# A change to a kernel

A Trainium2 kernel in raw Bass. Each change is traced through the code before it is run; then its result is given, and at the end why.

## The inputs

From the reference program:

~~~python
kernel_name = 'mk_audio_tower_d1_tok_audfeat4096_r4_a85da6'
~~~

The reference program's inputs, by name, type and shape:

~~~text
x: float32 [32, 750, 320]
L0_tok_w1: float32 [1024, 2560]
L0_tok_w2: float32 [1024, 512]
L0_tok_ln_pre_w: float32 [2560]
L0_tok_ln_post_w: float32 [1024]
L0_attn_wq_a: float32 [256, 1024]
L0_attn_q_a_ln_w: float32 [256]
L0_attn_wq_b: float32 [4096, 256]
L0_attn_wkv_a: float32 [128, 1024]
L0_attn_kv_a_ln_w: float32 [64]
L0_attn_wkv_b: float32 [6144, 64]
L0_attn_wo: float32 [1024, 4096]
L0_ffn_base_W: float32 [1024, 1024]
L0_ffn_base_b: float32 [1024]
L0_ffn_router_W: float32 [15, 1024]
L0_ffn_router_b: float32 [15]
L0_ffn_A: float32 [8, 16, 1024]
L0_ffn_B: float32 [8, 1024, 16]
L0_ffn_expert_map: int32 [15]
~~~

## The kernel

This version passes the check below. Parts that the changes do not touch are left out, as marked.

~~~python
# ... lines 1 to 3 stand in the diff
import concourse.bass as bass
from concourse import mybir
F32 = mybir.dt.float32
F32R = mybir.dt.float32r
BF16 = mybir.dt.bfloat16
I32 = mybir.dt.int32
ALU = mybir.AluOpType
ACT = mybir.ActivationFunctionType
AX = mybir.AxisListType
P = 128
BATCH, SEQ = 32, 94
TOK = BATCH * SEQ
TILES = -(-TOK // P)
TOKP = TILES * P
# ... lines 18 to 24 left out
PAIRS = NH // 2
NOPE, VD = 64, 128
GROUPS, GB = 8, 4
GT = GB * SEQ
EXP, RANK = 8, 16
NR = 2 * EXP - 1
# ... lines 31 to 36 left out
def stage(k, m, d, unroll, n):
# ... lines 38 to 40 left out
    if isinstance(k, int) and not 0 <= item < n:
        return None
    return item, place, body
def first(item, n):
    return isinstance(item, int) and item < n
def run_steps(eng, n, depth, unroll, body, last=0, at=None):
# ... lines 47 to 50 left out
    head = {} if at is None else {"head_slot": {eng.engine: at}}
    with eng.bass.Fori(peel, n // unroll - last, engines=[eng.engine], **head) as k:
# ... lines 53 to 59 left out
class Link:
    def __init__(self, eng, sem, per_step):
        self.eng, self.sem, self.per_step = eng, sem, per_step
# ... lines 63 to 65 left out
    def __call__(self, ins):
        self.n += 1
        ins.then_inc(self.sem, 1)
        self.eng.wait_ge(self.sem, self.base + self.n)
    def settle(self):
        self.n += 1
        self.eng.sem_inc(self.sem, 1)
    def fill(self):
        left = self.per_step - self.n
        assert left >= 0, self.n
        if left:
            self.eng.sem_inc(self.sem, left)
def newton(nc, link, w, y, t):
    link(nc.vector.scalar_tensor_tensor(t, y, y, w, ALU.mult, ALU.mult))
    link(nc.vector.scalar_tensor_tensor(y, t, 1.5, y, ALU.add, ALU.mult))
def inv_sqrt(nc, link, v, w, y, t):
# ... lines 82 to 84 left out
    link(nc.vector.tensor_scalar(yi, yi, -1, 0x5F3759DF, ALU.mult, ALU.add))
    for _ in range(3):
        newton(nc, link, w, y, t)
INV_SQRT_LINKS = 8
class Memory:
# ... lines 90 to 93 left out
    def sb(self, name, shape, dt=F32):
        return self.ctx.enter_context(self.nc.sbuf_tensor(f"{self.name}_{name}", shape, dt))
    def ps(self, name, shape, dt=F32):
        return self.ctx.enter_context(self.nc.psum_tensor(f"{self.name}_{name}", shape, dt))
    def sem(self, name):
        s = self.nc.alloc_semaphore(f"{self.name}_{name}")
        self.given.append(s)
        return s
# ... lines 102 to 104 left out
    def stored(self, name, n):
        return [Memory.whole.enter_context(self.nc.semaphore(f"{self.name}_{name}{i}")) for i in range(n)]
    def sems(self, name, n):
        return [self.sem(f"{name}{i}") for i in range(n)]
class Splitter:
    RING = 4
    MOST = 8
    def __init__(self, nc):
        self.nc = nc
        mem = Memory(nc, Memory.whole, "split")
        self.loaded = mem.sems("loaded", self.MOST)
        self.hi_done = mem.sem("hi_done")
        self.lo_done = mem.sem("lo_done")
# ... lines 118 to 121 left out
        part.of, part.raw, part.sources = self, raw, sources
        part.before, part.loads, part.ring = self.done, list(self.loads), len(raw)
# ... lines 124 to 128 left out
class WeightPieces:
    def into(self, parts):
        self.parts = parts
    def load(self, sp, n):
        split = self.before + n - self.ring + 1
        if split > 0:
            sp.wait_ge(self.of.lo_done, split)
        sp.dma_start(self.at(n), self.sources[n]).then_inc(self.of.loaded[n % self.ring], 16)
    def at(self, n):
        return self.raw[n % self.ring][:, 0:self.sources[n].shape[-1]]
    def split_hi(self, act, n):
        hi, _, factor = self.parts[n]
        r = self.ring
        act.wait_ge(self.of.loaded[n % r], self.loads[n % r] + 16 * (n // r + 1))
        by = {} if factor is None else {"scale": factor}
        self.of.nc.scalar.activation(hi, self.at(n), ACT.Copy, **by).then_inc(self.of.hi_done, 1)
    def split_lo(self, dve, n):
        hi, lo, factor = self.parts[n]
        nc = self.of.nc
        dve.wait_ge(self.of.hi_done, self.before + n + 1)
        if factor is None:
            ins = nc.vector.tensor_tensor(lo, self.at(n), hi, ALU.subtract)
        else:
            ins = nc.vector.scalar_tensor_tensor(lo, self.at(n), factor, hi, ALU.mult, ALU.subtract)
        ins.then_inc(self.of.lo_done, 1)
    def wait(self, eng, n):
        eng.wait_ge(self.of.lo_done, self.before + n + 1)
# ... lines 156 to 167 left out
    for _ in range(3):
# ... lines 169 to 175 left out
        self.op_b = ALU.subtract if minus_b else ALU.add
LOW, HIGH = 0, 1
SET, NEG, ADD, SUB_, FROM = "set", "neg", "add", "sub", "from"
SEVEN = [
# ... lines 180 to 187 left out
class Slots:
    def __init__(self, n):
        self.n, self.at = n, []
    def take(self, owner):
        self.at.append(owner)
        return len(self.at) - 1
    def slot(self, k):
        return k % self.n
    def uses(self, k):
        return k // self.n + 1
    def before(self, k):
        return self.at[k - self.n] if k >= self.n else None
def tok_up(nc, d, ident):
    KH = KIN // 2
    PAIR = 3
    NI = len(SEVEN)
    STEPS = NI * PAIR * KH
    MB = 4
    W = 502
    NS, NT, NR, NWR = KH + 2, 5, 6, 6
    with ExitStack() as ctx:
        mem = Memory(nc, ctx, "up")
# ... lines 210 to 214 left out
        raw = [mem.sb(f"raw{i}", [P, W]) for i in range(NR)]
        both = [mem.sb(f"both{i}", [P, W]) for i in range(2)]
# ... lines 217 to 221 left out
        zero = mem.sb("zero", [P, 4, TOKP - TOK])
# ... lines 223 to 226 left out
        w_in = mem.sems("w_in", NWR)
# ... lines 228 to 232 left out
        hi_done = mem.sem("hi_done")
        lo_done = mem.sem("lo_done")
# ... lines 235 to 238 left out
        sum_done = mem.sem("sum_done")
# ... lines 240 to 242 left out
        taken = mem.sem("taken")
# ... lines 244 to 316 left out
        def _(sp):
            def load_weights(q):
                p, kk = SEVEN[q // KH], q % KH
                for k, (mh, kh) in zip(w_of[q], p.a):
                    old = w_slots.before(k)
                    if old is not None:
                        sp.wait_ge(s_lo_done, old + 1)
                    sp.dma_start(w_raw[w_slots.slot(k)][:],
                                 d["w1"][:, KH * kh + kk, HID * mh:HID * mh + HID]).then_inc(w_in[w_slots.slot(k)], 16)
            def load_x(s):
                i, pr, kk = place(s)
                for k, (kh, nh) in zip(x_of[s], SEVEN[i].b):
                    old = raws.before(k)
                    if old is not None:
                        if is_sum(old):
                            sp.wait_ge(both_done, nth_sum[old] + 1)
                        else:
                            sp.wait_ge(lo_done, old + 1)
                        if old in squared:
                            sp.wait_ge(sq_done, squared.index(old) + 1)
                    sp.dma_start(raw[raws.slot(k)][:, 0:width(pr)],
                                 d["x_f"][:, KH * kh + kk, cols(pr, nh)]).then_inc(raw_in[raws.slot(k)], 16)
# ... lines 339 to 356 left out
            sp.dma_start(d["g_t"][:, :, TOK:TOKP], zero[:]).then_inc(g_stored, 16)
# ... lines 358 to 363 left out
        def _(pool):
            def weights_sum(q):
                a, b = (w_raw[w_slots.slot(k)] for k in w_of[q])
                pool.wait_ge(scaled, 2 * nth_w_sum[q] + 2)
                nc.gpsimd.tensor_tensor(a[:], a[:], b[:], SEVEN[q // KH].op_a).then_inc(sum_done, 1)
            nc.gpsimd.memset(ones[:], 1.0).then_inc(ones_set, 1)
            nc.gpsimd.memset(zero[:], 0.0).then_inc(zero_set, 1)
            for s in range(STEPS):
                i, pr, kk = place(s)
                w = width(pr)
                if is_sum(s):
                    n = nth_sum[s]
                    for k in x_of[s]:
                        pool.wait_ge(raw_in[raws.slot(k)], 16 * raws.uses(k))
                    if n >= 2:
                        pool.wait_ge(lo_done, sums[n - 2] + 1)
                    a, b = (raw[raws.slot(k)][:, 0:w] for k in x_of[s])
                    nc.gpsimd.tensor_tensor(both[n % 2][:, 0:w], a, b, SEVEN[i].op_b).then_inc(both_done, 1)
                if s in sums_at:
                    weights_sum(sums_at[s])
                if s in by_pool:
                    nh = SEVEN[i].b[0][1]
# ... lines 386 to 392 left out
                    nc.gpsimd.tensor_tensor(acc, acc, sq[sq_of[s]][:, 0:w], ALU.add).then_inc(sq_pooled, 1)
        @block.scalar
        def _(act):
            act.wait_ge(fac_in, 16)
            def first_piece(q):
                p, kk = SEVEN[q // KH], q % KH
                for k, (mh, kh) in zip(w_of[q], p.a):
                    act.wait_ge(w_in[w_slots.slot(k)], 16 * w_slots.uses(k))
# ... lines 401 to 403 left out
                    else:
                        dst, sem = w_raw[w_slots.slot(k)], scaled
# ... lines 406 to 412 left out
            def second_piece(q):
                if len(SEVEN[q // KH].a) == 2:
                    act.wait_ge(sum_done, nth_w_sum[q] + 1)
                    free_slot(q)
                    nc.scalar.activation(s_hi[q % NS][:], w_raw[w_slots.slot(w_of[q][0])][:], ACT.Copy).then_inc(s_hi_done, 1)
            first_piece(0)
            for s in range(STEPS):
# ... lines 420 to 426 left out
                else:
                    k = x_of[s][0]
                    act.wait_ge(raw_in[raws.slot(k)], 16 * raws.uses(k))
# ... lines 430 to 432 left out
                nc.scalar.activation(t_hi[s % NT][:, 0:w], src, ACT.Copy).then_inc(hi_done, 1)
                if s in squared:
                    nh = SEVEN[i].b[0][1]
                    k = x_of[s][0]
                    act.wait_ge(raw_in[raws.slot(k)], 16 * raws.uses(k))
                    if s in first_in:
                        dst = ssq[:, cols(pr, nh)]
                    else:
                        dst = sq[sq_of[s]][:, 0:w]
                        if adders.index(s) >= 2:
                            old = adders[adders.index(s) - 2]
                            if old in by_dve:
                                act.wait_ge(sq_added, by_dve.index(old) + 1)
                            else:
                                act.wait_ge(sq_pooled, by_pool.index(old) + 1)
                    nc.scalar.activation(dst, raw[raws.slot(k)][:, 0:w], ACT.Square).then_inc(sq_done, 1)
# ... lines 449 to 451 left out
                if g in RATE_AT and kk == 4:
                    for n, c in enumerate(RATE_AT[g]):
# ... lines 454 to 456 left out
                        nc.scalar.activation(ssq[:, a:a + 3 * SUB], bank[:, 0:3 * SUB], ACT.Copy).then_inc(rate_taken, 1)
                        nc.scalar.activation(ssq[:, a + 3 * SUB:a + wc], bank[:, 7 * SUB - wc:4 * SUB],
                                             ACT.Copy).then_inc(rate_taken, 1)
# ... lines 460 to 464 left out
        def _(dve):
# ... lines 466 to 480 left out
            def take(g, m):
                i, pr = g // PAIR, g % PAIR
                w = width(pr)
                dve.wait_ge(used, KH * g + KH)
                src = ps[g % 2][m][:, 0:w]
                for mh, nh, how in SEVEN[i].into:
                    c = c_t[:, MB * mh + m, cols(pr, nh)]
                    if how != SET and how != NEG:
                        dve.wait_ge(taken, 4 * (g - PAIR) + m + 1)
                    if how == SET:
                        ins = nc.vector.tensor_copy(c, src)
                    elif how == NEG:
                        ins = nc.vector.tensor_scalar(c, src, -1.0, None, ALU.mult)
                    elif how == FROM:
                        ins = nc.vector.tensor_tensor(c, c_t[:, MB * 0 + m, cols(pr, nh)], src, ALU.subtract)
                    else:
                        ins = nc.vector.tensor_tensor(c, c, src, ALU.add)
                ins.then_inc(taken, 1)
# ... lines 499 to 506 left out
            for s in range(STEPS):
# ... lines 508 to 512 left out
                dve.wait_ge(hi_done, s + 1)
# ... lines 514 to 517 left out
                nc.vector.tensor_tensor(t_lo[s % NT][:, 0:w], src, t_hi[s % NT][:, 0:w], ALU.subtract).then_inc(lo_done, 1)
                if s in by_dve:
                    n = by_dve.index(s)
                    nh = SEVEN[i].b[0][1]
# ... lines 522 to 565 left out
        def _(pe):
# ... lines 567 to 606 left out
def tok_down(nc, d, split, ring, ident, qn_hi, qn_lo, k_t, ow, ox):
    W = QR + KR + RO
    with ExitStack() as ctx:
        mem = Memory(nc, ctx, "down")
# ... lines 611 to 701 left out
        U = 6
# ... lines 703 to 705 left out
        def fold(k, m, at=D_F):
# ... lines 707 to 714 left out
        def _(sp):
            def body(k, m):
# ... lines 717 to 734 left out
                if s is not None:
                    p, b, turn = s
# ... lines 737 to 747 left out
        def _(pool):
# ... lines 749 to 751 left out
            def body(k, m):
                s = fold(k, m)
                if s is not None:
                    p, b, turn = s
                    pool.wait_ge(fold_in[b], 96 * turn + 96)
                    if not first(p, 2):
                        pool.wait_ge(wq_stored[b], 16 * turn)
# ... lines 759 to 765 left out
                if s is not None:
                    p, b, turn = s
# ... lines 768 to 771 left out
                if s is not None:
# ... lines 773 to 791 left out
                    nc.gpsimd.tensor_tensor(qk[b][:, QR + KR:W], by_cos[:], by_sin[:], ALU.add).then_inc(key_done, 1)
                s = fold(k, m)
                if s is not None:
                    p, b, turn = s
# ... lines 796 to 803 left out
        def _(act):
# ... lines 805 to 814 left out
            def fold_hi():
                for j in range(4):
# ... lines 817 to 819 left out
                    nc.scalar.activation(wga_hi[:, j, :], ps_a[j % 2][:, 0:W], ACT.Copy).then_inc(wga_hi_done, 1)
            def fold_half(f, n):
                p, b, turn = f
                act.wait_ge(f_made, 3 * p + 2 + n)
                if n == 0 and not first(p, 2):
                    act.wait_ge(wv_stored[b], 16 * turn)
                nc.scalar.activation(wv_out[b][:, 512 * n:512 * n + 512], ps_f[:], ACT.Copy).then_inc(f_out, 1)
            def body(k, m):
                s = stage(k, m, 0, U, TILES)
                if s is not None:
# ... lines 830 to 833 left out
                    nc.scalar.activation(g_hi[u][:], g_raw[u % 2][:], ACT.Copy).then_inc(ghi_done, 1)
# ... lines 835 to 838 left out
                if f is not None:
                    p, b, turn = f
# ... lines 841 to 843 left out
                    if not first(p, 2):
                        act.wait_ge(wq_stored[b], 16 * turn)
# ... lines 846 to 867 left out
                if s is not None:
# ... lines 869 to 871 left out
                    nc.scalar.activation(y[b], z[:], ACT.Copy, scale=vec[b][:, 1:2]).then_inc(y_done, 1)
# ... lines 873 to 896 left out
                if s is not None:
# ... lines 898 to 900 left out
                    nc.scalar.activation(qn_hi[:, :, cols], ps_d[:, 0:2 * P].rearrange("p (c n) -> p c n", c=2),
                                         ACT.Copy).then_inc(qhi_done, 1)
                    nc.scalar.activation(k_t[:, cols], ps_d[:, 2 * P:3 * P], ACT.Copy).then_inc(qhi_done, 1)
            run_steps(act, TILES, DEPTH, U, body)
        @block.vector
        def _(dve):
            link = Link(dve, link_sem, 19)
            def centre():
                dve.wait_ge(mean_made, 1)
                for n in range(KM):
                    nc.vector.tensor_tensor(wa[:, n, :], wa[:, n, :], ps_d[:, 0:W], ALU.subtract).then_inc(centred, 1)
            def fold_lo():
                for j in range(4):
                    dve.wait_ge(wga_hi_done, j + 1)
                    nc.vector.tensor_tensor(wga_lo[:, j, :], ps_a[j % 2][:, 0:W], wga_hi[:, j, :],
                                            ALU.subtract).then_inc(wga_lo_done, 1)
            def body(k, m):
                s = stage(k, m, 0, U, TILES)
                if s is not None:
                    t, u, kb = s
                    dve.wait_ge(ghi_done, t + 1)
                    nc.vector.tensor_tensor(g_lo[u][:], g_raw[u % 2][:], g_hi[u][:],
                                            ALU.subtract).then_inc(glo_done, 1)
# ... lines 924 to 929 left out
                if s is not None:
# ... lines 931 to 952 left out
                    nc.vector.tensor_scalar(v[:, 6:7], v[:, 3:4], LN_EPS, None, ALU.add).then_inc(yvar_done, 1)
# ... lines 954 to 984 left out
                if s is not None:
# ... lines 986 to 988 left out
                    nc.vector.tensor_tensor(qn_lo[:, :, cols], ps_d[:, 0:2 * P].rearrange("p (c n) -> p c n", c=2),
                                            qn_hi[:, :, cols], ALU.subtract).then_inc(qlo_done, 1)
# ... lines 991 to 996 left out
        def _(pe):
            def fold_q(f, h):
                p, b, turn = f
                if h == 0:
                    pe.wait_ge(fold_in[b], 96 * turn + 96)
# ... lines 1002 to 1011 left out
            def fold_v(f, n):
                p, b, turn = f
# ... lines 1014 to 1088 left out
def attention(nc, d, ow, ox, ident, qn_hi, qn_lo, k_t):
    with ExitStack() as ctx:
        mem = Memory(nc, ctx, "attn")
        cos = mem.sb("cos", [P, GT])
        sin = mem.sb("sin", [P, GT])
        k_tb = mem.sb("k_tb", [P, TOK])
        v = mem.sb("v", [P, BATCH, KR])
        mask = mem.sb("mask", [P, SEQ])
# ... lines 1097 to 1107 left out
        total = [mem.sb(f"total{i}", [P, 8]) for i in range(2)]
        share = [mem.sb(f"share{i}", [P, 8]) for i in range(2)]
        NPR = 4
        NPT = 4
        prob = [mem.sb(f"prob{i}", [P, 2, GT]) for i in range(NPR)]
        prob_t = [mem.sb(f"prob_t{i}", [P, 2, GT]) for i in range(NPT)]
        o_t = [mem.sb(f"o_t{i}", [P, GT]) for i in range(2)]
        zero = mem.sb("zero", [P, PAIRS, TOKP - TOK])
# ... lines 1116 to 1120 left out
        ps_v = [ps_s[:, 0, :], ps_s[:, 1, :], ps_t[:, 0, :], ps_t[:, 1, :]]
        w_in = mem.sems("w_in", 2)
# ... lines 1123 to 1131 left out
        scored = mem.sem("scored")
        masked = mem.sem("masked")
        top_done = mem.sem("top_done")
        bias_done = mem.sem("bias_done")
        exp_done = mem.sem("exp_done")
        share_done = mem.sem("share_done")
        prob_done = mem.sem("prob_done")
        turned = mem.sem("turned")
        prob_t_done = mem.sem("prob_t_done")
        weighed = mem.sem("weighed")
# ... lines 1142 to 1147 stand in the diff
        keys_done = mem.sem("keys_done")
        pad_stored = mem.stored("pad_stored", 1)[0]
        block = ctx.enter_context(nc.Block())
        N = PAIRS * GROUPS
        U = 2 * GROUPS
        D_S, D_N, D_T, D_O = 1, 2, 4, 8
        D_V = (7, 6)
        DEPTH = D_O
        PREP = 4
        def weights_of(k, m, at):
            if m % GROUPS != at:
# ... lines 1159 to 1165 stand in the diff
        def _(sp):
# ... lines 1167 to 1177 stand in the diff
                    if not first(p, 2):
                        sp.wait_ge(w_lo_done, 2 * p - 2)
                    sp.dma_start(w_raw[w][:], d["wq_pair"][p]).then_inc(w_in[w], 16)
                s = stage(k, m, D_O, U, N)
                if s is not None:
                    j, u, kb = s
                    g = u % GROUPS
# ... lines 1185 to 1195 stand in the diff
        def _(pe):
            for b in range(BATCH):
                last = nc.tensor.transpose(ps_v[b // 8][0:SEQ, KR * (b % 8):KR * (b % 8) + KR],
                                           k_t[0:KR, SEQ * b:SEQ * b + SEQ], ident[0:KR, 0:KR])
                if b % 8 == 7:
                    last.then_inc(v_made, 1)
            def body(k, m):
                s = stage(k, m, 0, U, N)
                if s is not None:
                    j, u, kb = s
# ... lines 1206 to 1218 left out
                s = stage(k, m, D_S, U, N)
                if s is not None:
# ... lines 1221 to 1224 left out
                    else:
                        pe.wait_ge(v_done, 4)
                        pe.wait_ge(keys_done, 2)
# ... lines 1228 to 1230 left out
                    for h, (q, keys) in enumerate(((q_a[u % 2], k_t), (q_b[u % 2], k_tb))):
                        for b in range(GB):
                            at = GT * g + SEQ * b
                            last = nc.tensor.matmul(ps_s[0:SEQ, h, SEQ * b:SEQ * b + SEQ], q[:, SEQ * b:SEQ * b + SEQ],
                                                    keys[:, at:at + SEQ], start=True, stop=True)
                    last.then_inc(scored, 1)
                s = stage(k, m, D_T, U, N)
                if s is not None:
# ... lines 1239 to 1242 left out
                    for h in range(2):
                        for b in range(GB):
                            part = slice(SEQ * b, SEQ * b + SEQ)
                            last = nc.tensor.transpose(ps_t[0:SEQ, h, part], prob[u % NPR][0:SEQ, h, part],
                                                       ident[0:SEQ, 0:SEQ])
                    last.then_inc(turned, 1)
                for back in D_V if m % 2 == 1 else ():
                    s = stage(k, m, back, U, N)
                    if s is not None:
                        j, u, kb = s
                        g = u % GROUPS
                        pe.wait_ge(prob_t_done, j + 1)
                        if not first(j, 2):
                            pe.wait_ge(o_done, j - 1)
                        for b in range(GB):
                            for h in range(2):
                                last = nc.tensor.matmul(ps_o[u % 2][64 * h:64 * h + 64, SEQ * b:SEQ * b + SEQ],
                                                        v[0:96, GB * g + b, :],
                                                        prob_t[u % NPT][0:96, h, SEQ * b:SEQ * b + SEQ],
                                                        start=True, stop=True)
                        last.then_inc(weighed, 1)
# ... lines 1264 to 1275 stand in the diff
            def body(k, m):
                s = stage(k, m, 0, U, N)
                if s is not None:
                    j, u, kb = s
                    act.wait_ge(latent_made, j + 1)
                    if not first(j, 2):
# ... lines 1282 to 1287 stand in the diff
                            p, w, kb = s
                            if c == 0:
                                act.wait_ge(w_in[w], 16 * kb + 16)
                                if not first(p, 2):
                                    act.wait_ge(latent_made, GROUPS * (p - 1))
                            nc.scalar.activation(w_hi[w][:, c, :], w_raw[w][:, c, :], ACT.Copy).then_inc(w_hi_done, 1)
                s = stage(k, m, D_T, U, N)
                if s is not None:
                    j, u, kb = s
                    act.wait_ge(turned, j + 1)
                    if not first(j, NPT):
                        act.wait_ge(weighed, j - NPT + 1)
                    nc.scalar.activation(prob_t[u % NPT][0:SEQ, :, :], ps_t[0:SEQ, :, 0:GT],
                                         ACT.Copy).then_inc(prob_t_done, 1)
                s = stage(k, m, D_S, U, N)
                if s is not None:
                    j, u, kb = s
                    act.wait_ge(bias_done, j + 1)
                    for h in range(2):
                        for b in range(GB):
                            n = GB * h + b
                            part = slice(SEQ * b, SEQ * b + SEQ)
                            last = nc.scalar.activation(prob[u % NPR][0:SEQ, h, part], prob[u % NPR][0:SEQ, h, part], ACT.Exp,
# ... lines 1311 to 1335 stand in the diff
                    j, u, kb = s
                    dve.wait_ge(rope_made, j + 1)
                    if not first(j, 1):
                        dve.wait_ge(rope_a_done, j)
# ... lines 1340 to 1345 stand in the diff
                            p, w, kb = s
                            split(w, p, c)
                s = stage(k, m, D_O, U, N)
                if s is not None:
                    j, u, kb = s
                    dve.wait_ge(weighed, j + 1)
                    if not first(j, 2):
                        dve.wait_ge(o_stored[u % 2], 16 * bodied(0, kb, u, 2))
                    nc.vector.tensor_copy(o_t[u % 2][:], ps_o[u % 2][:, 0:GT]).then_inc(o_done, 1)
                s = stage(k, m, D_S, U, N)
                if s is not None:
# ... lines 1357 to 1360 left out
                    p4 = prob[u % NPR][0:SEQ, :, :].rearrange("p h (b k) -> p h b k", b=GB)
                    nc.vector.tensor_tensor(p4, ps_s[0:SEQ, :, 0:GT].rearrange("p h (b k) -> p h b k", b=GB),
                                            mask[0:SEQ, :].unsqueeze(1).unsqueeze(1).broadcast_to((SEQ, 2, GB, SEQ)),
                                            ALU.add).then_inc(masked, 1)
                s = stage(k, m, 0, U, N)
                if s is not None:
# ... lines 1367 to 1370 left out
                    nc.vector.tensor_tensor(q_b[u % 2][0:64, :], by_cos[0:64, :], by_sin[0:64, :],
                                            ALU.add).then_inc(rope_b_done, 1)
                s = stage(k, m, D_S, U, N)
                if s is not None:
                    j, u, kb = s
                    p4 = prob[u % NPR][0:SEQ, :, :].rearrange("p h (b k) -> p h b k", b=GB)
                    dve.wait_ge(masked, j + 1)
                    nc.vector.tensor_reduce(top[0:SEQ, :].rearrange("p (h b) -> p h b", h=2), p4, AX.X,
                                            ALU.max).then_inc(top_done, 1)
                    dve.wait_ge(top_done, j + 1)
                    if not first(j, 2):
                        dve.wait_ge(exp_done, j - 1)
                    nc.vector.tensor_scalar(bias[u % 2][0:SEQ, :], top[0:SEQ, :], -SCALE, None,
                                            ALU.mult).then_inc(bias_done, 1)
                s = stage(k, m, D_N, U, N)
                if s is not None:
                    j, u, kb = s
                    dve.wait_ge(exp_done, j + 1)
# ... lines 1389 to 1400 stand in the diff
                s = stage(k, m, 0, U, N)
                if s is not None:
                    j, u, kb = s
                    pool.wait_ge(swap_done, j + 1)
                    if not first(j, 1):
                        pool.wait_ge(rope_b_done, j)
                    nc.gpsimd.tensor_tensor(by_sin[:], swapped[:], sin[:], ALU.mult).then_inc(sin_done, 1)
                    pool.wait_ge(sin_done, j + 1)
                    if not first(j, 2):
                        pool.wait_ge(scored, j - 1)
                    nc.gpsimd.tensor_tensor(q_a[u % 2][64:P, :], by_cos[64:P, :], by_sin[64:P, :],
                                            ALU.add).then_inc(rope_a_done, 1)
                s = stage(k, m, D_N, U, N)
                if s is not None:
                    j, u, kb = s
                    pool.wait_ge(share_done, j + 1)
                    pool.wait_ge(rope_a_done, min(j + D_N + 1, N) if isinstance(j, int) else j + D_N + 1)
# ... lines 1418 to 1425 stand in the diff
    SLOTS, EARLY, KB = 14, 8, 8
    def __init__(self, nc, mem, ring, source):
        self.nc, self.source = nc, source
        self.raw = [r[:, 512 * i:512 * i + 512] for r in ring for i in range(2)]
        self.first_hi = mem.sb("s_hi", [P, self.EARLY, 512], F32R)
        self.first_lo = mem.sb("s_lo", [P, self.EARLY, 512], F32R)
        self.hi = [self.first_hi[:, i, :] for i in range(self.EARLY)]
        self.lo = [self.first_lo[:, i, :] for i in range(self.EARLY)]
        self.w_in = mem.sems("w_in", len(self.raw))
        self.sum_done = mem.sem("sum_done")
# ... lines 1436 to 1464 stand in the diff
            self.nc.gpsimd.tensor_tensor(self.at(q), self.at(q), self.at(q, 1),
                                         OUT_SEVEN[q // self.KB].op_b).then_inc(self.sum_done, 1)
    def split_hi(self, act, q):
        if q in self.sums:
            act.wait_ge(self.sum_done, self.sums.index(q) + 1)
        else:
            self.landed(act, q)
        old = q - self.SLOTS
        if old >= 0:
            act.wait_ge(self.used, 24 * (old // self.KB) + 22 + old % self.KB // 4 + 1)
        self.nc.scalar.activation(self.hi[self.slot(q)], self.at(q), ACT.Copy).then_inc(self.hi_done, 1)
    def split_lo(self, dve, q):
        dve.wait_ge(self.hi_done, q + 1)
        self.nc.vector.tensor_tensor(self.lo[self.slot(q)], self.at(q), self.hi[self.slot(q)],
                                     ALU.subtract).then_inc(self.lo_done, 1)
    def wait(self, pe, q):
        pe.wait_ge(self.lo_done, q + 1)
class OutRaw:
    SLOTS, PAIR = 8, TILES // 2
    def __init__(self, nc, mem, source):
        self.nc, self.source = nc, source
        self.all = mem.sb("raw", [P, self.SLOTS, 512])
        self.raw = [self.all[:, i, :].rearrange("p (k n) -> p k n", n=P) for i in range(self.SLOTS)]
        self.raw_in = mem.sems("raw_in", self.SLOTS)
        self.both_done = mem.sem("both_done")
        self.lo_done = mem.sem("lo_done")
        self.steps = 2 * self.PAIR * len(OUT_SEVEN)
        self.slots = Slots(self.SLOTS)
        self.of = {s: [self.slots.take((s, n)) for n, _ in enumerate(self.product(s).a)] for s in range(self.steps)}
        self.sums = [s for s in range(self.steps) if len(self.of[s]) == 2]
    def place(self, s):
        return s // (2 * self.PAIR), s // 2 % self.PAIR, s % 2
    def product(self, s):
        return OUT_SEVEN[self.place(s)[0]]
    def tile(self, mh, pr):
        return self.PAIR * (1 - mh) + pr
    def at(self, s, n=0):
        return self.raw[self.slots.slot(self.of[s][n])]
    def landed(self, eng, s):
        for k in self.of[s]:
            eng.wait_ge(self.raw_in[self.slots.slot(k)], 16 * self.slots.uses(k))
    def load(self, sp, s):
        i, pr, half = self.place(s)
        for k, (mh, kh) in zip(self.of[s], OUT_SEVEN[i].a):
            old = self.slots.before(k)
            if old is not None:
                if old[1] == 1:
                    sp.wait_ge(self.both_done, self.sums.index(old[0]) + 1)
                else:
                    sp.wait_ge(self.lo_done, old[0] + 1)
            at, t = 8 * kh + 4 * half, self.tile(mh, pr)
            sp.dma_start(self.raw[self.slots.slot(k)], self.source[:, at:at + 4, P * t:P * t + P]
                         ).then_inc(self.raw_in[self.slots.slot(k)], 16)
OUT_SEVEN = [
# ... lines 1519 to 1526 left out
def attn_out(nc, d, ow, ox, wf, tiles, h_in):
    NT, NB = 5, 8
    with ExitStack() as ctx:
        mem = Memory(nc, ctx, "out")
        ow.more(mem)
# ... lines 1532 to 1536 left out
        hi_done = mem.sem("hi_done")
        taken = mem.sem("taken")
        h_stored = mem.sem("h_stored")
        block = ctx.enter_context(nc.Block())
        STEPS, PAIR, KB = ox.steps, ox.PAIR, ow.KB
# ... lines 1542 to 1544 left out
        for q in range(KB, ow.total):
            p, kk = q // KB, q % KB
            at = 24 * (p - 1) + 3 + 3 * kk if kk < 6 else 24 * p + 1
            splits.setdefault(at, []).append(q)
        loads = {}
        for at, qs in splits.items():
            loads.setdefault(max(0, at - 3), []).extend(qs)
        adds = {}
        for at, qs in splits.items():
# ... lines 1554 to 1556 left out
        def _(sp):
            def load_y(pr, nh):
                for mh in range(2):
                    t = ox.tile(mh, pr)
                    sp.dma_start(c_t[t][:, 512 * nh:512 * nh + 512],
                                 d["y"][t, :, 512 * nh:512 * nh + 512]).then_inc(y_in[2 * nh + pr % 2], 16)
            def store(final, mh, pr):
                t = ox.tile(mh, pr)
                sp.wait_ge(taken, PAIR * final + pr + 1)
                sp.dma_start(d["h"][t], c_t[t]).then_inc(h_stored, 16)
            for s in range(STEPS):
# ... lines 1568 to 1578 left out
                if s == STEPS - 14:
                    sp.wait_ge(ow.lo_done, ow.total)
# ... lines 1581 to 1588 left out
        def _(pool):
            for s in range(STEPS):
                if s in ox.sums:
                    ox.landed(pool, s)
                    nc.gpsimd.tensor_tensor(ox.at(s), ox.at(s), ox.at(s, 1),
                                            ox.product(s).op_a).then_inc(ox.both_done, 1)
# ... lines 1595 to 1597 left out
        def _(act):
            for s in range(STEPS):
                if s in ox.sums:
                    act.wait_ge(ox.both_done, ox.sums.index(s) + 1)
                else:
                    ox.landed(act, s)
                if s >= NT:
                    act.wait_ge(ow.used, s - NT + 1)
                nc.scalar.activation(t_hi[s % NT][:], ox.at(s), ACT.Copy).then_inc(hi_done, 1)
# ... lines 1607 to 1609 left out
        def _(dve):
            def take(g):
                i, pr = g // PAIR, g % PAIR
                dve.wait_ge(ow.used, 2 * g + 2)
                if i < 2:
                    dve.wait_ge(y_in[2 * (1 - i) + pr % 2], 32 * (pr // 2) + 32)
                if g >= PAIR:
                    dve.wait_ge(taken, g - PAIR + 1)
                for mh, nh, how in OUT_SEVEN[i].into:
                    c = c_t[ox.tile(mh, pr)][:, 512 * nh:512 * nh + 512]
                    ins = nc.vector.tensor_tensor(c, c, ps[g % NB][:], ALU.add if how == ADD else ALU.subtract)
                ins.then_inc(taken, 1)
            for s in range(STEPS):
                dve.wait_ge(hi_done, s + 1)
                nc.vector.tensor_tensor(t_lo[s % NT][:], ox.at(s), t_hi[s % NT][:],
                                        ALU.subtract).then_inc(ox.lo_done, 1)
# ... lines 1626 to 1632 left out
        def _(pe):
            for s in range(STEPS):
                i, pr, half = ox.place(s)
                g = s // 2
                if half == 0 and g >= NB:
                    pe.wait_ge(taken, g - NB + 1)
                pe.wait_ge(ox.lo_done, s + 1)
                for j in range(4):
                    kk = 4 * half + j
                    q = KB * i + kk
                    if pr == 0:
                        ow.wait(pe, q)
# ... lines 1645 to 1648 left out
                last.then_inc(ow.used, 1)
# ... lines 1650 to 1654 left out
def ffn(nc, d, wf, h, h_in, ident):
    with ExitStack() as ctx:
        mem = Memory(nc, ctx, "ffn")
# ... lines 1658 to 1662 left out
        EARLY = Splitter.RING
# ... lines 1664 to 1707 left out
        o_stored = mem.sems("o_stored", 2)
# ... lines 1709 to 1713 left out
        U = 6
# ... lines 1715 to 1717 left out
        def _(sp):
            def body(k, m):
                s = stage(k, m, D_L + 1, U, TILES)
                if s is not None:
                    t, u, kb = s
                    sp.wait_ge(o_done, t + 1)
                    sp.dma_start(d["out"][t], o[u % 2][:]).then_inc(o_stored[u % 2], 16)
# ... lines 1725 to 1740 left out
            for b in range(2):
                sp.wait_ge(o_stored[b], 16 * TILES // 2)
        @block.gpsimd
        def _(pool):
            pool.wait_ge(bias_in, 16)
            def body(k, m):
                s = stage(k, m, 0, U, TILES)
                if s is not None:
# ... lines 1749 to 1752 left out
                    nc.gpsimd.tensor_tensor(res[u % 3][:], h[u % 3][:], bias[:], ALU.add).then_inc(res_done, 1)
            run_steps(pool, TILES, DEPTH, U, body)
        @block.scalar
        def _(act):
            for n in range(EARLY):
                wf.split_hi(act, n)
            def body(k, m):
# ... lines 1760 to 1766 left out
                if s is not None:
# ... lines 1768 to 1770 left out
                    for c in range(2):
                        act.wait_ge(x_turned, 2 * t + c + 1)
                        nc.scalar.activation(xt_hi[u % 2][:, 4 * c:4 * c + 4, :], ps_x[c][:],
                                             ACT.Copy).then_inc(xhi_done, 1)
# ... lines 1775 to 1778 left out
                if s is not None:
# ... lines 1780 to 1783 left out
                    nc.scalar.activation(ht_hi[:], ps_x[0][:, 0, :], ACT.Copy).then_inc(hhi_done, 1)
            run_steps(act, TILES, DEPTH, U, body)
        @block.vector
        def _(dve):
            link = Link(dve, link_sem, INV_SQRT_LINKS + 4 + 11)
            table_link = Link(dve, table_sem, 0)
            def body(k, m):
                s = stage(k, m, D_L, U, TILES)
                if s is not None:
# ... lines 1793 to 1820 left out
                    nc.vector.tensor_reduce(we[:], pick[:], AX.X, ALU.add).then_inc(link_sem, 1)
# ... lines 1822 to 1827 left out
                if s is not None:
                    t, u, kb = s
                    for c in range(2):
                        dve.wait_ge(xhi_done, 2 * t + c + 1)
                        nc.vector.tensor_tensor(xt_lo[u % 2][:, 4 * c:4 * c + 4, :], ps_x[c][:],
                                                xt_hi[u % 2][:, 4 * c:4 * c + 4, :], ALU.subtract).then_inc(xlo_done, 1)
# ... lines 1834 to 1855 left out
                if s is not None:
                    t, u, kb = s
                    dve.wait_ge(hhi_done, t + 1)
                    nc.vector.tensor_tensor(ht_lo[:], ps_x[0][:, 0, :], ht_hi[:], ALU.subtract).then_inc(hlo_done, 1)
                    dve.wait_ge(lora_made, t + 1)
                    dve.wait_ge(res_done, t + 1)
                    if not first(t, 2):
                        dve.wait_ge(o_stored[u % 2], 16 * nth(kb, u, 2) - 16)
# ... lines 1864 to 1874 left out
        def _(pe):
# ... lines 1876 to 1888 left out
            def turn(s):
# ... lines 1890 to 1900 left out
            def body(k, m):
# ... lines 1902 to 1912 left out
                if sl is not None:
                    t, u, kb = sl
                    pe.wait_ge(hw_done, t + 1)
                    pe.wait_ge(xlo_done, min(2 * t + 2 * (D_L - D_X) + 1, 2 * TILES) if isinstance(t, int)
# ... lines 1917 to 1933 left out
def build(nc, d):
    with ExitStack() as ctx:
        Memory.whole = ctx
        mem = Memory(nc, ctx, "all")
# ... lines 1938 to 1942 left out
        k_t = shared.sb("k_t", [P, TOKP])
        h = [k_t[:, DM * i:DM * i + DM] for i in range(3)]
        h_in = shared.sems("h_in", 3)
        with ExitStack() as early:
            mem = Memory(nc, early, "early")
            ow = OutWeights(nc, mem, ring, d["wvo"])
            ox = OutRaw(nc, mem, d["o_t"])
# ... lines 1950 to 2044 left out
~~~

## The check

Each version is built for the chip and then run in the instruction-level simulator with its race detector on. The run must end, and the outputs must be finite and agree with the reference within bounds. A version can fail by a data race, a semaphore race, a deadlock, NaN or inf, wrong values, a read of memory that it has not written, or a refusal by the build. The simulator fills memory that was never written with NaN and refuses most reads of bytes that still belong to an earlier tile. The race detector takes semaphore waits and drains, with what follows from them, as order. Queue order serves between TensorE's matmuls and transposes, except in the row-tile case below; on another engine it does not order a compute instruction's write after an earlier compute instruction's read, whatever the distance. It also counts as data races, when nothing orders them, two engines on one PSUM bank and 32-partition quadrant, reads included; two matmuls from different row tiles of one tiling mode into one bank and quadrant; and two Pool instructions in which different Q7 cores both read or both write the same 16 partitions, the cores being counted from each operand's start partition. A wait on an engine's compute instruction covers its earlier compute instructions. Most reads of SBUF or PSUM bytes last written under another tensor's name are refused, padding included.

## Change 1, to the kernel above

~~~diff
--- before.py
+++ after.py
@@ -1,3 +1,4 @@
+import itertools
 import math
 from contextlib import ExitStack
 import numpy as np
@@ -1142,6 +1143,7 @@
         o_done = mem.sem("o_done")
         o_stored = mem.sems("o_stored", 2)
         zeroed = mem.sem("zeroed")
+        cleared = mem.sem("cleared")
         table_in = mem.sem("table_in")
         v_made = mem.sem("v_made")
         v_done = mem.sem("v_done")
@@ -1159,7 +1161,7 @@
                 return None
             return stage(k, m // GROUPS, -1, 2, PAIRS)
         def early(k, m, at):
-            return m - at if isinstance(k, int) and k == 0 and 0 <= m - at < ow.KB else None
+            return k if m == at and (not isinstance(k, int) or k < ow.KB) else None
         def bodied(n, kb, u, per):
             return kb * (U // per) + u // per + n
         @block.sync
@@ -1167,11 +1169,9 @@
             sp.dma_start(w_raw[0][:], d["wq_pair"][0]).then_inc(w_in[0], 16)
             for dst, name in ((sin, "sin"), (cos, "cos"), (mask, "mask")):
                 sp.dma_start(dst[:], d[name]).then_inc(table_in, 16)
-            for q in range(4):
-                ow.load(sp, q)
             def body(k, m):
-                if early(k, m, 6) is not None and early(k, m, 6) < 4:
-                    ow.load(sp, 4 + early(k, m, 6))
+                if early(k, m, 2) is not None:
+                    ow.early_load(sp, early(k, m, 2))
                 s = stage(k, m // GROUPS, -1, 2, PAIRS) if m % GROUPS == 0 else None
                 if s is not None:
                     p, w, kb = s
@@ -1185,11 +1185,11 @@
                     sp.wait_ge(o_done, j + 1)
                     sp.dma_start(d["o_t"][:, 2 * kb + u // GROUPS, GT * g:GT * g + GT],
                                  o_t[u % 2][:]).then_inc(o_stored[u % 2], 16)
+                if isinstance(k, int) and k == N // U - 1 and 4 <= m < 4 + ox.SLOTS:
+                    for b in range(2):
+                        sp.wait_ge(o_stored[b], 16 * N // 4)
+                    ox.load(sp, m - 4)
             run_steps(sp, N, DEPTH, U, body, last=1)
-            for s in range(ox.SLOTS):
-                for b in range(2):
-                    sp.wait_ge(o_stored[b], 16 * N // 4)
-                ox.load(sp, s)
             for b in range(2):
                 sp.wait_ge(o_stored[b], 16 * N // 2)
         @block.tensor
@@ -1264,12 +1264,14 @@
             run_steps(pe, N, DEPTH, U, body, at=0)
         @block.scalar
         def _(act):
-            for i in range(4):
-                act.wait_ge(v_made, i + 1)
-                if i == 0:
-                    act.wait_ge(zeroed, 1)
-                nc.scalar.activation(v[0:SEQ, 8 * i:8 * i + 8, :], ps_v[i][0:SEQ, :].rearrange("p (b r) -> p b r", b=8),
-                                     ACT.Copy).then_inc(v_done, 1)
+            def values_and_keys():
+                act.wait_ge(zeroed, 1)
+                for i in range(4):
+                    act.wait_ge(v_made, i + 1)
+                    nc.scalar.activation(v[0:SEQ, 8 * i:8 * i + 8, :],
+                                         ps_v[i][0:SEQ, :].rearrange("p (b r) -> p b r", b=8),
+                                         ACT.Copy).then_inc(v_done, 1)
+                nc.scalar.activation(k_tb[64:P, :], k_t[0:64, 0:TOK], ACT.Copy).then_inc(keys_done, 1)
             act.wait_ge(w_in[0], 16)
             for c in range(2):
                 nc.scalar.activation(w_hi[0][:, c, :], w_raw[0][:, c, :], ACT.Copy).then_inc(w_hi_done, 1)
@@ -1282,6 +1284,8 @@
                         act.wait_ge(scored, j - 1)
                     nc.scalar.activation(q_a[u % 2][0:64, :], ps_l[0:64, 0:GT], ACT.Copy)
                     nc.scalar.activation(q_b[u % 2][64:P, :], ps_l[64:P, 0:GT], ACT.Copy).then_inc(latent_done, 1)
+                    if first(j, 1):
+                        values_and_keys()
                     for c in range(2):
                         s = weights_of(k, m, PREP + c)
                         if s is not None:
@@ -1311,25 +1315,20 @@
                                                         bias=bias[u % 2][0:SEQ, n:n + 1], scale=SCALE,
                                                         accum_out=total[u % 2][0:SEQ, n:n + 1])
                     last.then_inc(exp_done, 1)
-                if early(k, m, 5) is not None:
-                    ow.split_hi(act, early(k, m, 5))
-            act.wait_ge(zeroed, NPT + 2)
-            nc.scalar.activation(k_tb[64:P, :], k_t[0:64, 0:TOK], ACT.Copy).then_inc(keys_done, 1)
+                if early(k, m, 11) is not None:
+                    ow.early_hi(act, early(k, m, 11))
+            act.wait_ge(cleared, NPT)
             run_steps(act, N, DEPTH, U, body, last=1)
         @block.vector
         def _(dve):
             nc.vector.memset(v[64:P], 0.0).then_inc(zeroed, 1)
-            for i in range(NPT):
-                nc.vector.memset(prob_t[i][64:P], 0.0).then_inc(zeroed, 1)
-            nc.vector.memset(zero[:], 0.0).then_inc(zeroed, 1)
             def split(w, p, c):
                 dve.wait_ge(w_hi_done, 2 * p + (c + 1))
                 nc.vector.tensor_tensor(w_lo[w][:, c, :], w_raw[w][:, c, :], w_hi[w][:, c, :],
                                         ALU.subtract).then_inc(w_lo_done, 1)
-            nc.vector.tensor_copy(k_tb[0:64, :], k_t[64:P, 0:TOK]).then_inc(keys_done, 1)
-            dve.wait_ge(table_in, 48)
             split(0, 0, 0)
             split(0, 0, 1)
+            dve.wait_ge(table_in, 48)
             def body(k, m):
                 s = stage(k, m, 0, U, N)
                 if s is not None:
@@ -1340,6 +1339,8 @@
                         dve.wait_ge(rope_b_done, j)
                     nc.vector.tensor_tensor(by_cos[:], ps_r[:, 0:GT], cos[:], ALU.mult)
                     nc.vector.stream_shuffle(swapped[:], ps_r[:, 0:GT], swap).then_inc(swap_done, 1)
+                    if first(j, 1):
+                        nc.vector.tensor_copy(k_tb[0:64, :], k_t[64:P, 0:TOK]).then_inc(keys_done, 1)
                     for c in range(2):
                         s = weights_of(k, m, PREP + 1 + c)
                         if s is not None:
@@ -1389,12 +1390,16 @@
                     if not first(j, 2):
                         dve.wait_ge(prob_done, j - 1)
                     nc.vector.reciprocal(share[u % 2][0:SEQ, :], total[u % 2][0:SEQ, :]).then_inc(share_done, 1)
-                if early(k, m, 6) is not None:
-                    ow.split_lo(dve, early(k, m, 6))
+                if early(k, m, 12) is not None:
+                    ow.early_lo(dve, early(k, m, 12))
             run_steps(dve, N, DEPTH, U, body, last=1)
         @block.gpsimd
         def _(pool):
-            pool.wait_ge(zeroed, NPT + 2)
+            for i in range(NPT):
+                nc.gpsimd.memset(prob_t[i][64:P], 0.0).then_inc(cleared, 1)
+            pool.wait_ge(cleared, NPT)
+            nc.gpsimd.memset(zero[:], 0.0).then_inc(cleared, 1)
+            pool.wait_ge(cleared, NPT + 1)
             pool.dma_start(d["o_t"][:, :, TOK:TOKP], zero[:]).then_inc(pad_stored, 16)
             pool.wait_ge(table_in, 48)
             def body(k, m):
@@ -1418,8 +1423,8 @@
                     p4 = prob[u % NPR][0:SEQ, :, :].rearrange("p h (b k) -> p (h b) k", b=GB)
                     nc.gpsimd.tensor_tensor(p4, p4, share[u % 2][0:SEQ, :].unsqueeze(2).broadcast_to((SEQ, 8, SEQ)),
                                             ALU.mult).then_inc(prob_done, 1)
-                if early(k, m, 5) is not None:
-                    ow.add(pool, early(k, m, 5))
+                if early(k, m, 9) is not None:
+                    ow.early_add(pool, early(k, m, 9))
             run_steps(pool, N, DEPTH, U, body)
             pool.wait_ge(pad_stored, 16)
 class OutWeights:
@@ -1436,29 +1441,50 @@
         self.hi_done = mem.sem("s_hi_done")
         self.lo_done = mem.sem("s_lo_done")
         self.used = mem.sem("used")
-        slots = Slots(len(self.raw))
         self.total = self.KB * len(OUT_SEVEN)
-        self.of = {q: [slots.take(q) for _ in OUT_SEVEN[q // self.KB].b] for q in range(self.total)}
-        self.slots = slots
+        taken, turn = [[] for _ in self.raw], itertools.cycle(range(len(self.raw)))
+        self.of, self.uses, self.old = {}, {}, {}
+        for q in range(self.total):
+            both = OUT_SEVEN[q // self.KB].b
+            self.of[q] = list(range(len(both))) if q < self.KB else [next(turn) for _ in both]
+            for i in self.of[q]:
+                self.old[q, i] = taken[i][-1] if taken[i] else None
+                taken[i].append(q)
+                self.uses[q, i] = len(taken[i])
         self.sums = [q for q in range(self.total) if len(self.of[q]) == 2]
     def more(self, mem):
         self.hi += [mem.sb(f"s_hi{i}", [P, 512], F32R)[:] for i in range(self.EARLY, self.SLOTS)]
         self.lo += [mem.sb(f"s_lo{i}", [P, 512], F32R)[:] for i in range(self.EARLY, self.SLOTS)]
     def at(self, q, n=0):
-        return self.raw[self.slots.slot(self.of[q][n])]
+        return self.raw[self.of[q][n]]
     def slot(self, q):
         return q % self.SLOTS
     def landed(self, eng, q):
-        for k in self.of[q]:
-            eng.wait_ge(self.w_in[self.slots.slot(k)], 16 * self.slots.uses(k))
+        for i in self.of[q]:
+            eng.wait_ge(self.w_in[i], 16 * self.uses[q, i])
     def load(self, sp, q):
-        for k, (kh, nh) in zip(self.of[q], OUT_SEVEN[q // self.KB].b):
-            old = self.slots.before(k)
-            if old is not None:
-                sp.wait_ge(self.lo_done, old + 1)
-            sp.dma_start(self.raw[self.slots.slot(k)],
-                         self.source[:, self.KB * kh + q % self.KB, 512 * nh:512 * nh + 512]
-                         ).then_inc(self.w_in[self.slots.slot(k)], 16)
+        for i, (kh, nh) in zip(self.of[q], OUT_SEVEN[q // self.KB].b):
+            if self.old[q, i] is not None:
+                sp.wait_ge(self.lo_done, self.old[q, i] + 1)
+            sp.dma_start(self.raw[i], self.source[:, self.KB * kh + q % self.KB, 512 * nh:512 * nh + 512]
+                         ).then_inc(self.w_in[i], 16)
+    def early_load(self, sp, q):
+        if not first(q, 1):
+            sp.wait_ge(self.lo_done, q)
+        for i, (kh, nh) in enumerate(OUT_SEVEN[0].b):
+            sp.dma_start(self.raw[i], self.source[:, self.KB * kh + q, 512 * nh:512 * nh + 512]
+                         ).then_inc(self.w_in[i], 16)
+    def early_add(self, pool, q):
+        for i in range(2):
+            pool.wait_ge(self.w_in[i], 16 * q + 16)
+        self.nc.gpsimd.tensor_tensor(self.raw[0], self.raw[0], self.raw[1], OUT_SEVEN[0].op_b).then_inc(self.sum_done, 1)
+    def early_hi(self, act, q):
+        act.wait_ge(self.sum_done, q + 1)
+        self.nc.scalar.activation(self.first_hi[:, q, :], self.raw[0], ACT.Copy).then_inc(self.hi_done, 1)
+    def early_lo(self, dve, q):
+        dve.wait_ge(self.hi_done, q + 1)
+        self.nc.vector.tensor_tensor(self.first_lo[:, q, :], self.raw[0], self.first_hi[:, q, :],
+                                     ALU.subtract).then_inc(self.lo_done, 1)
     def add(self, pool, q):
         if q in self.sums:
             self.landed(pool, q)
~~~

### Trace

1. The diff, in order.
   - `import itertools` is added.
   - A semaphore `cleared` is added.
   - `early` changes from "k == 0, eight values of m" to "one m, every trip k".
   - SP: four up-front `ow.load` calls become one `early_load` per trip at m = 2. The `ox.load` calls move into the last trip, m = 4..11.
   - ACT: the `v` copies and the `k_tb[64:P]` copy move into `values_and_keys()` at j = 0. The wait becomes `cleared` >= NPT, and `early_hi` runs at m = 11.
   - DVE: the memsets of `prob_t` and `zero` leave. The `k_tb[0:64]` copy moves to j = 0, the table wait follows the splits, and `early_lo` runs at m = 12.
   - Pool: takes over the memsets on `cleared`, and `early_add` runs at m = 9.
   - `OutWeights`: own tables `of`, `uses` and `old`. Early pieces use only `raw[0]` and `raw[1]`.

2. Trip counts. U = 2 * GROUPS = 16. `o_t` is read at `8 * kh + 4 * half`, four rows each, so there are 16 pairs and N = 128. N // U = 8 trips, k = 0..7, and KB = 8, so each trip takes one piece. A drain body with k = 8 is an integer and `k < ow.KB` returns None. Pool has no `last`, so its k = 7 is symbolic and is accepted by `not isinstance(k, int)`. All four engines handle q = 0..7.

3. Can the early chain race on `raw[0]` and `raw[1]`?
   - Load q waits `lo_done` >= q, skipped for q = 0 only.
   - Add waits `w_in[0]` and `w_in[1]` >= 16q + 16.
   - Hi waits `sum_done` >= q + 1, and lo waits `hi_done` >= q + 1.
   - For q = 3: load after lo of q = 2; `w_in` reaches 64; add; hi; lo makes `lo_done` 4; load 4 waits for 4.
   - Each reader of `raw[0]` and `raw[1]` (add, hi, lo) therefore precedes the next load. Only one DMA per `w_in` semaphore is in flight, which satisfies the Trainium skill's rule that only the full 16 means landed.

4. Can the chain deadlock? SP at (k,2) waits for DVE at (k-1,12), which waits for ACT at (k-1,11), which waits for Pool at (k-1,9), which waits for SP at (k-1,2). Pool's own body at m = 9 needs DVE's swap at m = 9 and `share_done` for two stages earlier. Those need ACT's latent copies up to m = 8 and Exp in body 8, before ACT blocks at the end of body 11. Each wait points backward, so no cycle appears.

5. Are the counts right afterwards in `attn_out`? For q = 8 the cycle begins at `raw[0]`, and `taken[0]` holds eight entries, so `uses` is 9 and the wait is 144 after 128. `raw[2]` starts at use 1 with its semaphore at 0. `old` for `raw[0]` is 7, giving `lo_done` >= 8. `sums` still contains 0..7 first, so `sum_done` continues at 9. The old code loaded four pieces into eight halves before any wait, which fits two halves per early piece. `early_add`'s fixed two operands therefore agree. Printed users of `self.slots` inside the class were all rewritten. Any use in the omitted lines cannot be seen.

6. New operands. `first_hi[:, q, :]` and `first_lo[:, q, :]` take a symbolic q. `qn_hi[:, :, cols]` is already written by ACT inside a loop. The tensors are the same ones that `self.hi` and `self.lo` slice, so names agree for later TensorE reads. All three operands of the lo subtraction start at partition 0.

7. Moved ox loads. At k = 7, m = 4..11, SP waits `o_stored[b]` >= 16 * 128 // 4 = 512, that is 32 stores each, j = 0..63, pairs 0..7. Do these loads read only those pairs? `take` adds product 0 into column half nh = 1 (`2 * (1 - i)`), on a single left operand and a two-part right one. In the seven-product scheme that is the kh = 0 block, rows 0..7. The table itself is left out, but the half-count wait fits this.
   - Steps 0..7 have pr = 0..3, so tiles 0..3 or 12..15, not the padded tile 23.
   - `old` is None for the first eight slots, so no wait on `both_done` arises here.
   - Concurrent stores are to pairs 14 and 15, disjoint rows.
   - Can other increments meet the 512? DVE waits for the prior store on each buffer before refilling `o_t`, so stores on one semaphore land in order.
   - SP's `last=1` makes k = 7 an integer, so the block is emitted.

8. `values_and_keys`. ACT at j = 0 waits `latent_made` >= 1, copies the latent, then waits `zeroed` >= 1 and `v_made` 1..4. TensorE issues the 32 transposes before its body, and DVE's first instruction is the `v[64:P]` memset, so all are reachable. TensorE's first scores, at D_S, wait `v_done` >= 4 and `keys_done` >= 2 before overwriting `ps_s`, and transposes into `ps_t` come later still. The rope for j = 0 needs nothing from the values, and `latent_done` is incremented before them. DVE's copy of `k_tb[0:64]` follows its shuffle, and nothing there waits for `keys_done`. No cycle.

9. Removed waits. ACT formerly waited `zeroed` >= NPT + 2. It now waits `cleared` >= 4 before the loop, which orders the Pool memsets of `prob_t[64:P]` before ACT's writes of rows 0..93. TensorE reads rows 0..95 after `prob_t_done`, and rows 94 and 95 are cleared. `v` rows 94 and 95 come from DVE, through `zeroed`, ACT and `v_done`. `k_t` is only read. DVE reads `cos` only after the table wait, now directly before its body; the splits need just `w_hi_done`.

10. Semaphore race on `cleared`? The fifth increment, from `zero`, follows Pool's own wait for 4, so ACT's wait for 4 is met only by the four memsets. The DMA of `zero` waits for 5.

11. Pool cores. The `prob_t[i][64:P]` memsets count cores from partition 64, while `zero` counts from 0. The wait for NPT stands between them, and the wait for NPT + 1 stands before the loop. In the body, the `q_a[64:P]` add precedes `early_add`, but the D_N stage waits `rope_a_done` for the current j: at (0,9), j = 7 and the value is 10, which is exactly this add. In the next body the `sin_done` wait covers `early_add` before another 64-based write. The Trainium skill states that consecutive Pool instructions do not order the cores, and these waits supply that order.

12. PSUM. While ACT reads the four `ps_v` banks, TensorE and DVE work on `ps_l` and `ps_r`, and DVE touches `ps_s` only after the first scores. No shared bank is met in the printed lines.

13. Weighing. No fault follows from the printed lines. The riskiest new access is the reuse of `raw[0]` and `raw[1]` every trip, closed by `sp.wait_ge(self.lo_done, q)`. Next is the earlier `ox.load`, closed by the 512 wait provided that product 0 is the kh = 0 block. A pass is forecast; the remaining doubt lies in omitted lines and in the symbolic index of `first_hi`.

Verdict before the run: it passes the check (chance of passing: 82 in 100).

### Result

The version passed the check.

## Why change 1 passed

A near version failed with a data race:

~~~text
RaceCondition: Serialization hazard (Pool instruction with Q7 core 0 writing SBUF partitions 64-79 then Pool instruction with Q7 core 4 writing SBUF partitions 64-79): the earlier instruction is Pool instruction #448 and engine Pool is only synchronized with Pool instructions through #444 when the current instruction issues; two Q7 cores both reading, or both writing, the same 16 SBUF partitions at the same time can corrupt data and hang the Pool engine (seen on trn2 hardware). Make the Pool engine wait for the earlier instruction's completion before it issues the current one.
Earlier instruction:
[cut]
~~~

From that version to this one:

~~~diff
--- before.py
+++ after.py
@@ -1398,4 +1398,5 @@
             for i in range(NPT):
                 nc.gpsimd.memset(prob_t[i][64:P], 0.0).then_inc(cleared, 1)
+            pool.wait_ge(cleared, NPT)
             nc.gpsimd.memset(zero[:], 0.0).then_inc(cleared, 1)
             pool.wait_ge(cleared, NPT + 1)
~~~

The easiest place to break is the start of the Pool block. Before the change the memsets of `prob_t[i][64:P]` and of `zero[:]` were `nc.vector` instructions, so no Q7 cores were involved. They are now `nc.gpsimd` instructions.

The deciding rule comes from the near version's message and from the check: two Q7 cores must not both write the same 16 SBUF partitions unordered, and cores are counted from each operand's start partition. `prob_t[i][64:P]` starts at 64, so core 0 writes partitions 64-79. `zero[:]` starts at 0, so core 4 writes partitions 64-79. The tensors differ, but the partitions are shared. The Trainium skill's GPSIMD page adds that a Pool instruction does not hold back the next one between cores.

The line `pool.wait_ge(cleared, NPT)` closes this: four increments of `cleared` must arrive before `zero` is written. It is the only line that the near version lacks. There, `pool.wait_ge(cleared, NPT + 1)` came after the `zero` memset, too late to order it. The message gives core 0 then core 4 on 64-79, with Pool instruction #448 uncovered and synchronization only through #444. The named instructions are cut, but the line that differs stands just between the `prob_t` memsets and the `zero` memset, and #445 to #448 fit the four `prob_t` memsets, so the pair is the last of these and the `zero` memset. The message says the hazard was seen on trn2 hardware.

The trace in hindsight. The forecast was right. Step 11 decided it: it set cores counted from 64 against cores counted from 0 and named the wait for NPT between them.

Step 7 is false in "Concurrent stores are to pairs 14 and 15". At k = 7, m = 4 the store has j = 7 * 16 + 4 - 8 = 108, and 108 // 8 = 13. Stores issued during m = 4..11 have j = 108..115, pairs 13 and 14. They are still disjoint from pairs 0..7.

Product 0's shape in steps 5 and 7, the ring size in step 5, `cols` in step 6 and the banks in step 12 rest on left-out lines. The pass settles, for the simulator, that the symbolic `first_hi` index builds and the early `ox.load` reads stored rows.

To carry over. When memsets or other writes move from VectorE to Pool, compare the start partitions of neighbouring Pool operands, even on different tensors. Where different Q7 cores both read or both write the same 16 partitions, check that a completion wait or an explicit drain stands between the two instructions, not after the second.
